# A change to a kernel

A Trainium2 kernel in Tile. Each change is traced through the code before it is run; then its result is given, and at the end why.

## The inputs

From the reference program:

~~~python
kernel_name = 'mk_gps_d2_gnn_r8_627e7e'
~~~

The reference program's inputs, by name, type and shape:

~~~text
x: float32 [1250, 512]
src: int32 [40000]
dst: int32 [40000]
edge_attr_64: float32 [40000, 64]
L0_gnn_W_l: float32 [512, 512]
L0_gnn_b_l: float32 [512]
L0_gnn_W_r: float32 [512, 512]
L0_gnn_gamma: float32 [512]
L0_gnn_beta: float32 [512]
L0_mix_W_qk: float32 [1024, 512]
L0_ffn_attn_norm_w: float32 [512]
L0_ffn_wq: float32 [512, 512]
L0_ffn_wk: float32 [512, 512]
L0_ffn_wv: float32 [512, 512]
L0_ffn_wo: float32 [512, 512]
L0_ffn_ffn_norm_w: float32 [512]
L0_ffn_router_w: float32 [512, 8]
L0_ffn_w1: float32 [8, 512, 2048]
L0_ffn_w2: float32 [8, 2048, 512]
L1_gnn_u: float32 [1, 16]
L1_gnn_W1: float32 [576, 1024]
L1_gnn_b1: float32 [1024]
L1_gnn_W2: float32 [1024, 512]
L1_gnn_b2: float32 [512]
L1_mix_w_qkv: float32 [512, 1536]
L1_mix_proj_mat: float32 [8, 64, 64]
L1_mix_w_proj: float32 [512, 512]
L1_mix_b_proj: float32 [512]
L1_ffn_router_w: float32 [512, 8]
L1_ffn_w1: float32 [8, 512, 256]
L1_ffn_b1: float32 [8, 256]
L1_ffn_w2: float32 [8, 256, 512]
L1_ffn_b2: float32 [8, 512]
~~~

## The kernel

This version passes the check below. Parts that the changes do not touch are left out, as marked.

~~~python
import contextlib
import numpy as np
import concourse.bass as bass
import concourse.tile as tile
from concourse import mybir
F32 = mybir.dt.float32
F32R = mybir.dt.float32r
F16 = mybir.dt.float16
BF16 = mybir.dt.bfloat16
I32 = mybir.dt.int32
U32 = mybir.dt.uint32
AF = mybir.ActivationFunctionType
OP = mybir.AluOpType
AX = mybir.AxisListType
PSUM = bass.MemoryType.PSUM
DRAM = bass.MemoryType.DRAM
IND = bass.IndirectOffsetOnAxis
P = 125
NT = 10
N = P * NT
D = 512
KB = D // 128
CH = ((0, 500), (500, 500), (1000, 250))
NE = 40000
EG = 80
EJ = 4
EW = 38
EH = 8
# ... lines 29 to 34 stand in the diff
    def __init__(self, tc, I, out, caps0, caps1, upto=99, dump=None):
        self.tc, self.nc, self.I, self.out = tc, tc.nc, I, out
        self.caps0, self.caps1 = caps0, caps1
        self.upto, self.dump = upto, dump or {}
        self.n = 0
    def pool(self, name, bufs=1, side=None, space=None):
        kw = {} if space is None else {"space": space}
        if side is not None:
            kw["side"] = side
        if space is not DRAM:
            kw["reuse_waits"] = "tile"
        return self.tc.tile_pool(name=name, bufs=bufs, **kw)
    def nm(self, s):
        self.n += 1
        return f"{s}_{self.n}"
    def split(self, hi, lo, src, hi_eng="act", lo_eng="dve"):
        nc = self.nc
        if hi_eng == "act":
            nc.scalar.activation(hi, src, AF.Copy)
        elif hi_eng == "dve":
            nc.vector.tensor_copy(hi, src)
        else:
            nc.gpsimd.tensor_copy(hi, src)
        e = nc.vector if lo_eng == "dve" else nc.gpsimd
        e.tensor_tensor(lo, src, hi.bitcast(F32), op=OP.subtract)
    def rsqrt(self, pool, v, scale, eps, w, tag=""):
        nc, p = self.nc, v.shape[0]
        t = lambda s, d=F32: pool.tile([128, w], d, tag="rs" + tag + s, name=self.nm("rs" + s))[:p]
        a, m, r, x, y = t("a"), t("m", I32), t("r", I32), t("x"), t("y")
        nc.vector.tensor_scalar(a, v, scale, eps, op0=OP.mult, op1=OP.add)
        nc.vector.tensor_scalar(m, a.bitcast(I32), 1, None, op0=OP.logical_shift_right)
        nc.vector.tensor_scalar(r, m, -1, 0x5F3759DF, op0=OP.mult, op1=OP.add)
        cur = r.bitcast(F32)
        for k in range(3):
            nxt = t(f"n{k}")
            nc.vector.tensor_tensor(x, cur, cur, op=OP.mult)
            nc.vector.scalar_tensor_tensor(y, x, -0.5, a, op0=OP.mult, op1=OP.mult)
            nc.vector.scalar_tensor_tensor(nxt, y, 1.5, cur, op0=OP.add, op1=OP.mult)
            cur = nxt
        return cur
    def load_w(self, raw_pool, pool, src, m, tag, dma=None, lo_eng="dve", hi_eng="act", kb=KB, raw_tag="wraw"):
        nc = self.nc
        hi = pool.tile([128, kb, m], F32R, tag=tag + "h", name=self.nm(tag + "h"))
        lo = pool.tile([128, kb, m], F32R, tag=tag + "l", name=self.nm(tag + "l"))
        for k in range(kb):
            raw = raw_pool.tile([128, m], F32, tag=raw_tag, name=self.nm(raw_tag))
            (dma or nc.sync).dma_start(raw, src[:, k, :])
            self.split(hi[:, k, :], lo[:, k, :], raw, lo_eng=lo_eng, hi_eng=hi_eng)
        return hi, lo
    def mm3(self, out, terms, start=True, stop=True):
        nc = self.nc
        seq = []
        for (ah, al), (bh, bl) in terms:
            seq += [(ah, bh), (ah, bl), (al, bh)]
        for i, (a, b) in enumerate(seq):
            nc.tensor.matmul(out, a, b, start=start and i == 0, stop=stop and i == len(seq) - 1)
# ... lines 91 to 93 left out
    def emit(self):
        nc, tc = self.nc, self.tc
        with contextlib.ExitStack() as es:
            self.const = es.enter_context(self.pool("const"))
            self.dram = es.enter_context(self.pool("dram", space=DRAM))
            c = self.const
            self.ident = c.tile([128, 128], F32, name="ident")
            nc.sync.dma_start(self.ident, self.I["ident"])
            C = self.C = {}
# ... lines 103 to 106 left out
            self.rdeg = self.dram.tile([1, N], F32, name="rdeg")
            self.B = self.dram.tile([EH * N, D + 4], F32, name="B")
            self.layer0()
    def layer0(self):
# ... lines 111 to 116 stand in the diff
                right = contextlib.ExitStack()
                pN = right.enter_context(self.pool("l0n", side="right"))
                self.xN = (pN.tile([P, NT, D], F32R, name="xNh"), pN.tile([P, NT, D], F32R, name="xNl"))
                pA = right.enter_context(self.pool("l0a", side="right"))
                self.A = pA.tile([P, N * NT], F16, name="A")
                self.front(pA)
                pM = e2.enter_context(self.pool("l0m"))
# ... lines 124 to 140 stand in the diff
            if "x2" in self.dump:
                nc.sync.dma_start(self.dump["x2"], self.acc)
            self.refill(self.B, max(self.caps1))
            self.edge_general()
            self.layer1()
    def edges(self, pA, one, wk, ps):
        nc, tc, I, ident = self.nc, self.tc, self.I, self.ident
# ... lines 148 to 150 left out
        tmp = ep.enter_context(self.pool("fre", side="right"))
        t = lambda s, w=P * EJ: tmp.tile([EG, w], F32, name="e" + s)
        sf, df, sh, sl, dr, ky, st = t("sf"), t("df"), t("sh"), t("sl"), t("dr"), t("ky"), t("st", 4)
# ... lines 154 to 159 left out
        nc.vector.tensor_reduce(st[:, 0:1], df, AX.X, OP.min)
        nc.vector.tensor_reduce(st[:, 1:2], df, AX.X, OP.max)
        nc.vector.tensor_scalar(st[:, 0:1], st[:, 0:1], float(N - EW), None, op0=OP.min)
        nc.vector.tensor_tensor(st[:, 2:3], st[:, 1:2], st[:, 0:1], op=OP.subtract)
        nc.vector.tensor_scalar(st[:, 3:4], st[:, 0:1], float(NT), None, op0=OP.mult)
        nc.vector.tensor_scalar(dr, df, st[:, 0:1], None, op0=OP.subtract)
        nc.vector.tensor_scalar(sh, sf, 1.0 / P, -62.0 / P, op0=OP.mult, op1=OP.add)
        nc.vector.tensor_scalar(sh, sh, MAGIC, None, op0=OP.add)
        nc.vector.tensor_scalar(sh, sh, MAGIC, None, op0=OP.subtract)
        nc.vector.scalar_tensor_tensor(sl, sh, -float(P), sf, op0=OP.mult, op1=OP.add)
        nc.vector.scalar_tensor_tensor(ky, dr, float(NT), sh, op0=OP.mult, op1=OP.add)
# ... lines 171 to 173 left out
        self.drd = self.dram.tile([P, EJ * EG], F32, name="drd")
# ... lines 175 to 177 left out
        for v, dst in ((ky, kyT), (sl, slT), (dr, drT)):
            pt = ps.tile([P, EJ, EG], F32, tag="mm", name=self.nm("pe"))
# ... lines 180 to 191 left out
        def group(g, psh):
# ... lines 193 to 200 left out
            with tc.issue_after(adds[-3].ins) if len(adds) > 2 else contextlib.nullcontext():
                at = nc.vector.value_load(base10[:, g:g + 1], min_val=0, max_val=(N - EW) * NT)
# ... lines 203 to 205 left out
    def front(self, pA):
        nc, tc, I = self.nc, self.tc, self.I
        A, ident, xT, xN = self.A, self.ident, self.xT, self.xN
        es = contextlib.ExitStack()
        one = es.enter_context(self.pool("fr1", bufs=1))
        wk = es.enter_context(self.pool("frw", bufs=2))
# ... lines 212 to 218 left out
        ph = contextlib.ExitStack()
        ph1 = [ph.enter_context(self.pool("frk", bufs=2)), ph.enter_context(self.pool("frk1"))]
        mv = one.tile([P, NT, 2], F32, name="mv")
        x = {}
        def norm(h):
            for i in range(5 * h, 5 * h + 5):
                x[i] = wk.tile([P, D], F32, tag="x", bufs=5, name=self.nm("x"))
                nc.sync.dma_start(x[i], I["x"][i * P:(i + 1) * P, :])
                s6 = wk.tile([P, 6], F32, tag="s6", name=self.nm("s6"))
                nc.vector.bn_stats(s6, x[i])
                nc.vector.bn_aggr(mv[:, i, :], s6)
            r = self.rsqrt(wk, mv[:, 5 * h:5 * h + 5, 1], 1.0, 1e-5, 5)
            for k in range(5):
                i = 5 * h + k
                xn = ph1[0].tile([P, D], F32, tag="xn", bufs=3, name=self.nm("xn"))
                nc.vector.tensor_scalar(xn, x[i], mv[:, i, 0:1], r[:, k:k + 1], op0=OP.subtract, op1=OP.mult)
                self.split(xN[0][:, i, :], xN[1][:, i, :], xn)
                pt = psm.tile([128, KB, P], F32, tag="mm", name=self.nm("tp"))
                for kb in range(KB):
                    nc.tensor.transpose(pt[:, kb, :], xn[:, kb * 128:(kb + 1) * 128], ident[:P, :P])
                s = slice(i * P, (i + 1) * P)
                self.split(xT[0][:, :, s], xT[1][:, :, s], pt)
# ... lines 241 to 247 left out
        W = {}
# ... lines 249 to 251 left out
        def mixk(i):
# ... lines 253 to 258 left out
            kh = ph1[0].tile([P, D], F32R, tag="kh", name=self.nm("kh"))
            kl = ph1[0].tile([P, D], F32R, tag="kl", name=self.nm("kl"))
# ... lines 261 to 268 left out
        def kvout():
            ps1 = psm.tile([128, KB, 2], F32, tag="mm", name="ksum")
# ... lines 271 to 313 left out
        def turn():
            ph.close()
            ph1[:] = [None, es.enter_context(self.pool("frq1"))]
            weights("q")
# ... lines 318 to 329 left out
    def neighbours(self, pA, mT):
        nc, tc, I = self.nc, self.tc, self.I
        A, xN = self.A, self.xN
        Av = A.rearrange("p (d s) -> p s d", s=NT)
        with contextlib.ExitStack() as es:
# ... lines 335 to 337 left out
            ps = es.enter_context(self.pool("psa", bufs=4, space=PSUM))
# ... lines 339 to 372 left out
    def general(self, mT, flag):
        nc, tc = self.nc, self.tc
        rv = nc.values_load(flag, min_val=0, max_val=1)
        BK, NB = 250, 8
        with contextlib.ExitStack() as es:
# ... lines 378 to 380 left out
            ps = es.enter_context(self.pool("psge", space=PSUM))
# ... lines 382 to 392 left out
            W = BK * NB // NT
            acc = one.tile([P, W, NT], F32, name="gacc")
            rd = one.tile([128, W], F32, name="grd")
            for o in list(range(0, N - W, W)) + [N - W]:
# ... lines 397 to 420 left out
                nc.scalar.dma_start(self.rdeg[:, o:o + W], rd[0:1, :])
                for m in range(KB):
                    w = slice(m * 128, (m + 1) * 128)
                    pt = ps.tile([128, W], F32, tag="m", name="gpm")
                    for k in range(2):
                        for s in range(NT):
                            nc.tensor.matmul(pt, self.xN[k].bitcast(F32)[:, s, w], acc[:, :, s],
                                             start=k == 0 and s == 0, stop=k == 1 and s == NT - 1)
                    a32 = wk.tile([128, W], F32, name="ga32")
                    nc.vector.tensor_tensor(a32, pt, rd, op=OP.mult)
                    self.split(mT[0][:, m, o:o + W], mT[1][:, m, o:o + W], a32)
    def gnn0(self, mT, hT):
        nc, tc, I, xT, ident = self.nc, self.tc, self.I, self.xT, self.ident
        with contextlib.ExitStack() as es:
            one = es.enter_context(self.pool("g01"))
            wk = es.enter_context(self.pool("g0w", bufs=2))
            ps = es.enter_context(self.pool("psg", bufs=4, space=PSUM))
            vec = one.tile([128, 3, KB], F32, name="gvec")
            nc.sync.dma_start(vec, I["gnn0v"])
            Wl = self.load_w(wk, one, I["wl"], D, "wl")
            Wr = self.load_w(wk, one, I["wr"], D, "wr")
            for m in range(KB):
                w = slice(m * 128, (m + 1) * 128)
                st = wk.tile([128, 3, 6], F32, tag="bst", name=self.nm("bst"))
                for c, (o, n) in enumerate(CH):
                    pt = ps.tile([128, 500], F32, tag="g", name=self.nm("g"))[:, :n]
                    self.mm3(pt, [((Y[0][:, kb, w], Y[1][:, kb, w]), (X[0][:, kb, o:o + n], X[1][:, kb, o:o + n]))
                                  for Y, X in ((Wr, xT), (Wl, mT)) for kb in range(KB)])
                    h = hT[:, m, o:o + n]
                    nc.scalar.activation(h, pt, AF.Relu, bias=vec[:, 0, m:m + 1])
                    nc.vector.bn_stats(st[:, c, :], h)
                mv = wk.tile([128, 2], F32, tag="bmv", name=self.nm("bmv"))
                nc.vector.bn_aggr(mv, st)
                r = self.rsqrt(wk, mv[:, 1:2], 1.0, 1e-5, 1)
                g = wk.tile([128, 2], F32, tag="bg", name=self.nm("bg"))
                nc.vector.tensor_tensor(g[:, 0:1], r, vec[:, 1, m:m + 1], op=OP.mult)
                nc.vector.tensor_tensor(g[:, 1:2], mv[:, 0:1], g[:, 0:1], op=OP.mult)
                nc.vector.tensor_tensor(g[:, 1:2], vec[:, 2, m:m + 1], g[:, 1:2], op=OP.subtract)
# ... lines 459 to 471 stand in the diff
            for o in range(0, NT, 2):
                ids = range(o, min(o + 2, NT))
# ... lines 474 to 480 stand in the diff
                        nc.tensor.transpose(pt[:, m * 128:(m + 1) * 128], hT[:, m, rows], ident)
                    nc.vector.tensor_tensor(r, pt, r, op=OP.add)
                    nc.sync.dma_start(acc[rows, :], r)
                    if "x1" in self.dump:
                        nc.sync.dma_start(self.dump["x1"][rows, :], r)
                    s6 = wk.tile([P, 6], F32, tag="s6", name=self.nm("s6"))
                    nc.vector.bn_stats(s6, r)
                    nc.vector.bn_aggr(mv[:, i, :], s6)
                    xs[i] = r
                rs = self.rsqrt(wk, mv[:, o:o + k, 1], 1.0, 1e-5, k)
                v = wk.tile([P, 2, 2], F32, tag="v", name=self.nm("v"))
                nc.vector.tensor_tensor(v[:, 0, :k], rs, rs, op=OP.mult)
                nc.vector.tensor_tensor(v[:, 0, :k], v[:, 0, :k], mv[:, o:o + k, 1], op=OP.mult)
# ... lines 494 to 502 stand in the diff
                        nc.tensor.transpose(pt[:, (i - o) * P:(i - o + 1) * P], ts[i][:, kb * 128:(kb + 1) * 128], ident[:P, :P])
                    h, l = (U[q][kb // 2][:, kb % 2, o * P:(o + k) * P] for q in range(2))
# ... lines 505 to 541 stand in the diff
                nc.vector.tensor_tensor(b[:, :, :X], pt[:, :4, X:], bc(cs[:, 1, i, :X], X), op=OP.mult)
                nc.vector.tensor_tensor(b[:, :, X:], pt[:, :4, :X], bc(cs[:, 1, i, X:], X), op=OP.mult)
                v = d["v"]
                for h in range(2):
# ... lines 546 to 562 stand in the diff
                mx = wk.tile([P, 10], F32, tag="mx", bufs=6, name=self.nm("mx"))
                for c, o in enumerate(range(0, n, CW)):
# ... lines 565 to 574 stand in the diff
                if k > 1:
                    nc.vector.tensor_reduce(mx[:, 3:4], mx[:, :k], AX.X, OP.max)
# ... lines 577 to 583 stand in the diff
                    nc.vector.tensor_reduce(mx[:, 8:9], mx[:, 5:5 + k], AX.X, OP.add)
                nc.vector.reciprocal(mx[:, 9:10], mx[:, 8:9] if k > 1 else mx[:, 5:6])
                return p, mx[:, 9:10]
# ... lines 587 to 598 stand in the diff
                            if full or not (a == 1 and b == 0):
                                u = (j + a) % 4 * P
                                nc.tensor.transpose(tp[:, a, b, :], ps[b][(j + a) // 4][:, u:u + P], ident[:P, :P])
                    if full:
                        self.split(ph, pl, tp)
                    else:
                        nc.gpsimd.memset(ph.bitcast(F32)[:, 1, 0, :], 0.0)
                        nc.gpsimd.memset(pl.bitcast(F32)[:, 1, 0, :], 0.0)
                        self.split(ph[:, 0], pl[:, 0], tp[:, 0])
                        self.split(ph[:, 1, 1], pl[:, 1, 1], tp[:, 1, 1])
                    for a in range(2):
                        for k, x in enumerate((ph, pl)):
                            nc.tensor.matmul(o, v[:, j + a, h, :], x[:, a].rearrange("p b c -> p (b c)"),
                                             start=j == 0 and a == 0 and k == 0, stop=j == last and a == 1 and k == 1)
                nc.scalar.activation(acc[main, :], o[other, :], AF.Copy)
                nc.vector.tensor_tensor(acc[main, :], o[main, :], acc[main, :], op=OP.add)
            def finish(hp, q, acc, rs):
# ... lines 616 to 645 stand in the diff
            nxt = first(0)
# ... lines 647 to 687 stand in the diff
        with self.pool("fill") as p:
            z = p.tile([116, D + 4], F32, name="z")
            nc.gpsimd.memset(z[:, :D], 0.0)
            nc.gpsimd.memset(z[:, D:], FAR)
            for e in range(EH):
                r = -(-most // 116)
                dst = self.B[e * N:e * N + 116 * r, :].rearrange("(p r) d -> p r d", r=r)
                nc.scalar.dma_start(dst, z.unsqueeze(1).to_broadcast([116, r, D + 4]))
    def refill(self, rows, most):
        nc = self.nc
        with self.pool("fill2") as p:
            z = p.tile([116, 4], F32, name="z2")
            nc.gpsimd.memset(z, FAR)
            for e in range(EH):
                r = -(-most // 116)
                dst = self.B[e * N:e * N + 116 * r, D:].rearrange("(p r) d -> p r d", r=r)
                nc.scalar.dma_start(dst, z.unsqueeze(1).to_broadcast([116, r, 4]))
    def moe(self, rt, caps, w1, w2, nf, fb, gelu, dst, bias=None, side=None):
        nc, tc, ident = self.nc, self.tc, self.ident
        CM = max(caps)
        _, ers = nc.values_load_multi_w_load_instructions(rt.erI, engines=[mybir.EngineType.SP], min_val=0, max_val=EH - 1)
        with contextlib.ExitStack() as es:
            wk = es.enter_context(self.pool("mow", bufs=2))
            psY = es.enter_context(self.pool("psY", space=PSUM))
            psH = es.enter_context(self.pool("psH", bufs=2, space=PSUM))
            psT = es.enter_context(self.pool("psX", bufs=2, space=PSUM))
            def piece(src, er, f, shape, name):
                raw = wk.tile([128, fb * D], F32, tag="raw", bufs=3, name=self.nm("raw"))
                nc.sync.dma_start(raw, src[bass.ds(er * nf + f, 1)].rearrange("o p x -> (o p) x"))
                p = [wk.tile([128, fb * D], F32R, tag="w" + h, bufs=3, name=self.nm(name + h)) for h in "hl"]
                self.split(p[0], p[1], raw)
                return [q.rearrange("p (a b) -> p a b", a=shape) for q in p]
            E = {}
            fillers = side(wk, psT) if side else []
            def take(r):
                er, cap = ers[r], caps[r]
                d = E[r] = dict(ts=[(o, min(128, cap - o)) for o in range(0, cap, 128)], gates=[], mine=[])
                X = d["X"] = [wk.tile([128, KB, CM], F32R, tag="x" + h, name=self.nm("x" + h)) for h in "hl"]
                for o, n in d["ts"]:
                    xr = wk.tile([128, D + 4], F32, tag="xr", bufs=4, name=self.nm("xr"))
                    nc.sync.dma_start(xr[:n], self.B[bass.ds(er * N + o, n), :])
                    tp = psT.tile([128, KB, 128], F32, tag="t", name=self.nm("xt"))
# ... lines 730 to 744 left out
            def hidden(r, f):
                d, cap, X = E[r], caps[r], E[r]["X"]
                A = piece(w1, ers[r], f, KB, "w1")
                d["w2"] = d.get("w2", {})
                d["w2"][f] = piece(w2, ers[r], f, fb, "w2")
                hT = [wk.tile([128, fb, CM], F32R, tag="h" + h, name=self.nm("h" + h)) for h in "hl"]
# ... lines 751 to 779 left out
            def give(r):
                d = E.pop(r)
                for (o, n), (gt, tk) in zip(d["ts"], d["gates"]):
                    tp = psT.tile([128, D], F32, tag="t", name=self.nm("yt"))
# ... lines 784 to 811 left out
    def overflow(self, rt, caps, w1, w2, nf, fb, gelu, dst, bias):
        nc, tc, C, ident = self.nc, self.tc, self.C, self.ident
        rv = nc.values_load(rt.flag, min_val=0, max_val=1)
        K = -(-(N - min(caps)) // P)
        with contextlib.ExitStack() as es:
# ... lines 817 to 819 left out
            ps = es.enter_context(self.pool("psov", bufs=2, space=PSUM))
# ... lines 821 to 827 left out
            want, at, on = (one.tile(W3, F32, name="ov" + s) for s in ("w", "a", "o"))
# ... lines 829 to 838 left out
            load = lambda t, w, engines, top: nc.values_load(flat(t)[:, bass.ds(w, 1)], engines=engines, min_val=0, max_val=top)
            with tc.For_i(0, EH * K, K) as ek:
# ... lines 841 to 846 left out
                with tc.For_i(0, K, 1) as k:
                    with tc.If(load(onI, ek + k, mybir.ALL_ENGINES, 1) > 0):
# ... lines 849 to 865 left out
                        uT = one.tile([128, KB, P], F32, name="ovu")
                        tp = ps.tile([128, KB, P], F32, tag="t", name="ovt")
# ... lines 868 to 872 left out
                        for f in range(nf):
# ... lines 874 to 877 left out
                            for q in range(fb):
                                ph = ps.tile([128, P], F32, tag="h", name="ovhp")
# ... lines 880 to 901 left out
    def edge_sums(self, wk, ps):
        nc, tc, I = self.nc, self.tc, self.I
# ... lines 904 to 912 left out
        def group(g):
            k = g % 2
            if k == 0:
                raw = wk.tile([P, 2 * EJ, 64], F32, tag="er", bufs=2, name=self.nm("er"))
# ... lines 917 to 924 left out
            with tc.issue_after(adds[-3].ins) if len(adds) > 2 else contextlib.nullcontext():
                at = nc.vector.value_load(self.baseI[:, g:g + 1], min_val=0, max_val=N - EW)
# ... lines 927 to 930 left out
        nc, tc, I, sT = self.nc, self.tc, self.I, self.sT
# ... lines 932 to 967 left out
    def layer1(self):
        nc, tc, I, ident, acc = self.nc, self.tc, self.I, self.ident, self.acc
        with contextlib.ExitStack() as es:
# ... lines 971 to 980 left out
            raw = lambda: wk.tile([128, D], F32, tag="raw", name=n_("raw"))
# ... lines 982 to 1013 left out
            S = [big.tile([128, N], F32R, name="S" + s) for s in "hl"]
            for o, n in CH:
                rd = wk.tile([128, 500], F32, tag="xs", bufs=4, name=n_("rd"))[:, :n]
# ... lines 1017 to 1031 left out
                    xs[i] = wk.tile([P, D], F32, tag="xs", bufs=4, name=n_("xs"))
# ... lines 1033 to 1104 left out
                    r = wk.tile([P, D], F32, tag="xs", bufs=4, name=n_("xs"))
# ... lines 1106 to 1110 left out
            rt = self.rt1 = Router(self, 1, I["rw1"])
            for c, (o, n) in enumerate(CH):
# ... lines 1113 to 1121 left out
                for b in range(o // P, (o + n) // P, 2):
# ... lines 1123 to 1144 left out
                        x3 = xs[i] = wk.tile([P, D], F32, tag="xs", bufs=4, name=n_("xs"))
# ... lines 1146 to 1153 left out
                    rs = self.rsqrt(wk, mv2[:, :, 1], 1.0, 1e-5, 2)
                    for i in (b, b + 1):
# ... lines 1156 to 1159 left out
                        uT = [so[:, k] for k in range(2)]
                        rt.tile(i, row, uT, wk, pst, psm, "m")
            rt.ranks(self.caps1, wk, psm, "m")
        self.moe(rt, self.caps1, I["moe1w1"], I["moe1w2"], 1, 2, AF.Gelu_apprx_tanh, self.out, bias=I["moe1b"])
class Router:
    def __init__(self, g, k, rw):
        nc, c, name = g.nc, g.const, f"r{k}"
        self.g, self.k = g, k
        t = lambda s, shape, d=F32: c.tile(shape, d, tag="rt" + s, name=name + s)
        self.w = [t("w" + s, [128, KB, EH], F32R) for s in "hl"]
        raw = t("raw", [128, KB, EH])
        nc.sync.dma_start(raw, rw)
        g.split(self.w[0], self.w[1], raw)
        self.acc = [t(f"acc{k}", [P, EH], BF16) for k in range(2)]
# ... lines 1174 to 1180 left out
    def tile(self, i, row, uT, wk, psT, ps1, pg="o"):
        g, nc, C = self.g, self.g.nc, self.g.C
        tp = psT.tile([128, KB, P], F32, tag="t", name=g.nm("rtp"))
        for kb in range(KB):
            nc.tensor.transpose(tp[:, kb, :], row[:, kb * 128:(kb + 1) * 128], g.ident[:P, :P])
        g.split(uT[0], uT[1], tp)
        pl = ps1.tile([P, EH], F32, tag=pg, name=g.nm("lg"))
        g.mm3(pl, [((uT[0][:, kb, :], uT[1][:, kb, :]), (self.w[0][:, kb, :], self.w[1][:, kb, :])) for kb in range(KB)])
        t = lambda s, shape, d=F32: wk.tile(shape, d, tag="r" + s, bufs=2, name=g.nm("r" + s))
        lg, m8, i8 = t("lg", [P, EH]), t("m8", [P, EH]), t("i8", [P, EH], U32)
        nc.vector.tensor_copy(lg, pl)
        nc.vector.max(m8, lg)
        nc.vector.max_index(i8, m8, lg)
        ix, gt, at, ri = t("ix", [P, 2]), t("gt", [P, 2]), t("at", [P, 2]), t("ri", [P, 2], I32)
        nc.vector.tensor_copy(ix, i8[:, :2])
        oh = t("oh", [P, 2, EH])
        nc.vector.tensor_tensor(oh, C["iota"][:P, :EH].unsqueeze(1).to_broadcast([P, 2, EH]),
                                ix.unsqueeze(2).to_broadcast([P, 2, EH]), op=OP.is_equal)
        sel = t("sel", [P, EH], BF16)
        nc.vector.tensor_tensor(sel, oh[:, 0, :], oh[:, 1, :], op=OP.add)
        pp = ps1.tile([P, EH], F32, tag=pg, name=g.nm("pp"))
        old, new = self.acc[i % 2], self.acc[(i + 1) % 2]
        nc.tensor.matmul(pp, C["tri"], sel, start=True, stop=False)
        nc.tensor.matmul(pp, C["one"][:, :P], old, start=False, stop=True)
        nc.vector.tensor_tensor(new, old, sel, op=OP.add)
        nc.vector.tensor_tensor(oh, oh, pp.unsqueeze(1).to_broadcast([P, 2, EH]), op=OP.mult)
        nc.vector.tensor_reduce(at, oh, AX.X, OP.add)
        nc.vector.scalar_tensor_tensor(ri, ix, float(N), at, op0=OP.mult, op1=OP.add)
        e2 = t("e2", [P, 2])
        nc.vector.tensor_tensor(e2[:, 0:1], m8[:, 1:2], m8[:, 0:1], op=OP.subtract)
        nc.scalar.activation(e2[:, 0:1], e2[:, 0:1], AF.Exp)
        nc.vector.tensor_scalar(e2[:, 1:2], e2[:, 0:1], 1.0, None, op0=OP.add)
        nc.vector.reciprocal(gt[:, 0:1], e2[:, 1:2])
        nc.vector.tensor_tensor(gt[:, 1:2], e2[:, 0:1], gt[:, 0:1], op=OP.mult)
        nc.gpsimd.tensor_copy(row[:, D:D + 1], C["tok"][:, i:i + 1])
        nc.gpsimd.tensor_copy(row[:, D + 1:D + 3], gt)
        nc.gpsimd.tensor_copy(row[:, D + 3:D + 4], ix[:, 0:1])
        for k in range(2):
            s = nc.gpsimd.indirect_dma_start(out=g.B[:, :], out_offset=IND(ap=ri[:, k:k + 1], axis=0), in_=row,
                                             in_offset=None)
            for q in self.scat:
                g.tc.declare_no_dep(s.ins, q.ins, reason="each row goes to a place of its own")
            self.scat.append(s)
    def ranks(self, caps, wk, ps1, pg="o"):
        g, nc, C = self.g, self.g.nc, self.g.C
        t = lambda s, shape: wk.tile(shape, F32, tag="k" + s, bufs=1, name=g.nm("k" + s))
        pc = ps1.tile([128, EH], F32, tag=pg, name=g.nm("pc"))
        nc.tensor.matmul(pc, C["one"], self.acc[NT % 2], start=True, stop=True)
        key, cm, cr = t("key", [128, EH]), t("cm", [128, EH, EH]), t("cr", [128, EH])
        iota = C["iota"][:, :EH]
        B3 = [128, EH, EH]
        b1 = lambda a: a.unsqueeze(1).to_broadcast(B3)
        b2 = lambda a: a.unsqueeze(2).to_broadcast(B3)
        nc.vector.tensor_copy(self.cnt, pc)
        nc.vector.scalar_tensor_tensor(key, self.cnt, float(EH), iota, op0=OP.mult, op1=OP.subtract)
        nc.vector.tensor_tensor(cm, b1(key), b2(key), op=OP.is_gt)
        nc.vector.tensor_reduce(self.rank, cm, AX.X, OP.add)
        r1 = t("r1", B3)
        nc.vector.tensor_tensor(r1, b1(self.rank), b2(iota), op=OP.is_equal)
        nc.vector.tensor_tensor(cm, r1, b1(iota), op=OP.mult)
        nc.vector.tensor_reduce(self.er, cm, AX.X, OP.add)
        nc.vector.tensor_copy(self.erI, self.er[0:1, :])
        nc.vector.tensor_tensor(cm, r1, b1(self.cnt), op=OP.mult)
        nc.vector.tensor_reduce(cr, cm, AX.X, OP.add)
        nc.vector.tensor_tensor(cr, cr, C["caps"][:, self.k, :], op=OP.is_gt)
        nc.vector.tensor_reduce(key[:, 0:1], cr, AX.X, OP.max)
        nc.vector.tensor_copy(self.flag, key[0:1, 0:1])
def emit(tc, I, out, caps0, caps1, **kw):
    Gps(tc, I, out, caps0, caps1, **kw).emit()
def layout(inputs):
    f = {k: np.asarray(v) for k, v in inputs.items()}
    rows = lambda w: np.ascontiguousarray(w.reshape(-1, 128, w.shape[-1]).transpose(1, 0, 2))
# ... lines 1253 to 1256 left out
    a["ident"] = np.eye(128, dtype=np.float32)
    a["iota16"] = np.tile(np.concatenate([np.arange(P), np.arange(EW * NT)]).astype(np.float16), (P, 1))
    a["wqk"] = rows(f["L0_mix_W_qk"].T)
    a["wl"] = rows(f["L0_gnn_W_l"].T)
    a["wr"] = rows(f["L0_gnn_W_r"].T)
    cols = lambda v: v.reshape(-1, 128).T
    a["gnn0v"] = np.ascontiguousarray(np.stack([cols(f["L0_gnn_" + k]) for k in ("b_l", "gamma", "beta")], 1))
    a["normw"] = cols(f["L0_ffn_attn_norm_w"])
    half = lambda w: w.reshape(D, 8, 32, 2).transpose(0, 1, 3, 2).reshape(D, 4, 128)
    qkv = np.concatenate([half(f["L0_ffn_wq"]), half(f["L0_ffn_wk"]), f["L0_ffn_wv"].reshape(D, 4, 128)], 2)
    a["wqkv"] = qkv.reshape(KB, 128, 4, 384).transpose(1, 2, 0, 3)
    a["wo"] = rows(f["L0_ffn_wo"])
    a["rope"] = rope()
    a["ffnw"] = f["L0_ffn_ffn_norm_w"].reshape(1, D)
    a["rw0"] = rows(f["L0_ffn_router_w"])
    a.update(constants())
    a["ea"] = f["edge_attr_64"].reshape(EG // 4, 4 * EJ, P, 64).transpose(0, 2, 1, 3).reshape(EG // 4, P, -1)
    qkv = f["L1_mix_w_qkv"]
    a["l1q"], a["l1k"], a["l1v"] = rows(qkv[:, :D].T), rows(qkv[:, D:2 * D].T), rows(qkv[:, 2 * D:])
    a["proj"] = f["L1_mix_proj_mat"].reshape(KB, 2, 64, 64).transpose(1, 2, 0, 3)
    a["wp"], a["b2"], a["bp"] = rows(f["L1_mix_w_proj"]), f["L1_gnn_b2"].reshape(1, D), f["L1_mix_b_proj"].reshape(1, D)
    w1 = f["L1_gnn_W1"]
    a["w1"], a["w1e"] = rows(w1[:D]), np.concatenate([w1[D:], w1[D:]])[:, None, :]
    a["w2"], a["b1"] = rows(f["L1_gnn_W2"]), cols(f["L1_gnn_b1"])
    a["rw1"] = rows(f["L1_ffn_router_w"])
    a["moe1w1"] = f["L1_ffn_w1"].reshape(EH, KB, 128, 256).transpose(0, 2, 1, 3).reshape(EH, 128, 1024)
    a["moe1w2"] = f["L1_ffn_w2"].reshape(EH, 2, 128, D).transpose(0, 2, 1, 3).reshape(EH, 128, 1024)
    bc = lambda b: b.reshape(EH, -1, 128).transpose(0, 2, 1)
# ... lines 1285 to 1297 stand in the diff
    import jax.numpy as jnp
    inv = 1.0 / 10000.0 ** (jnp.arange(0, 64, 2, dtype=jnp.float32) / 64)
    ang = np.asarray(jnp.arange(N, dtype=jnp.float32)[:, None] * inv[None, :])
    c, s = (np.asarray(f(ang)).astype(np.float32) for f in (jnp.cos, jnp.sin))
    t = np.stack([np.concatenate([c, c], 1), np.concatenate([-s, s], 1)])
    return t.reshape(2, NT, P, 64).transpose(2, 0, 1, 3)
def kernel(**inputs):
# ... lines 1305 to 1308 left out
    I = {k: nc.dram_tensor("in_" + k, a.shape, mybir.dt.from_np(a.dtype), kind="ExternalInput").ap() for k, a in arrays.items()}
    out = nc.dram_tensor("out", (N, D), F32, kind="ExternalOutput").ap()
# ... lines 1311 to 1314 left out
~~~

## The check

Each version is built for the chip and then run in the instruction-level simulator with its race detector on. The run must end, and the outputs must be finite and agree with the reference within bounds. A version can fail by a data race, a semaphore race, a deadlock, NaN or inf, wrong values, a read of memory that it has not written, or a refusal by the build. The simulator fills memory that was never written with NaN and refuses most reads of bytes that still belong to an earlier tile. Tile gives a tile its slot at its first write; tiles of one tag take their slots in the order in which the code first writes them, while other ready work may be reordered; a deadlock over slots is found when the kernel is built. The race detector takes semaphore waits and drains, with what follows from them, as order. Queue order serves between TensorE's matmuls and transposes, except in the row-tile case below; on another engine it does not order a compute instruction's write after an earlier compute instruction's read, whatever the distance. It also counts as data races, when nothing orders them, two engines on one PSUM bank and 32-partition quadrant, reads included; two matmuls from different row tiles of one tiling mode into one bank and quadrant; and two Pool instructions in which different Q7 cores both read or both write the same 16 partitions, the cores being counted from each operand's start partition. A wait on an engine's compute instruction covers its earlier compute instructions. Most reads of SBUF or PSUM bytes last written under another tensor's name are refused, padding included.

## Change 1, to the kernel above

~~~diff
--- before.py
+++ after.py
@@ -29,6 +29,8 @@
 MAGIC = 12582912.0
 FAR = 1048576.0
 CAP = 512
+BS, BT, BM = 4, 2, 1
+BP, BH, BR = 7, 3, 1
 CAPS0 = (464, 400, 384, 336, 304, 288, 288, 272)
 CAPS1 = (480, 400, 384, 352, 320, 304, 288, 272)
 class Gps:
@@ -111,6 +113,7 @@
         nc, tc, I = self.nc, self.tc, self.I
         with contextlib.ExitStack() as es:
             acc = self.acc = self.dram.tile([N, D], F32, name="acc")
+            self.t0 = self.dram.tile([N, D], F32, name="t0d")
             with contextlib.ExitStack() as e2:
                 pT = e2.enter_context(self.pool("l0t"))
                 xT = self.xT = (pT.tile([128, KB, N], F32R, name="xTh"), pT.tile([128, KB, N], F32R, name="xTl"))
@@ -124,17 +127,17 @@
                 mT = (pM.tile([128, KB, N], F32R, name="mTh"), pM.tile([128, KB, N], F32R, name="mTl"))
                 self.neighbours(pA, mT)
                 right.close()
+                self.at1 = es.enter_context(self.pool("at1", side="right"))
+                self.prepare()
                 hp = contextlib.ExitStack()
                 pH = hp.enter_context(self.pool("l0h", side="right"))
                 hT = pH.tile([128, KB, N], F32, name="hT")
                 self.gnn0(mT, hT)
             slots = es.enter_context(self.pool("slots", bufs=12))
-            hp2 = es.enter_context(self.pool("l0hh"))
-            H = self.H = hp2.tile([P, NT, D], F32, name="H")
-            U = self.pre0(hT, H, slots)
+            U = self.pre0(hT, slots)
             hp.close()
             self.fill(self.B, max(self.caps0 + self.caps1))
-            self.attention(U, H, slots)
+            self.attention(U, slots)
         with contextlib.ExitStack() as es:
             self.edge = es.enter_context(self.pool("edge"))
             self.moe(self.rt0, self.caps0, I["moe0w1"], I["moe0w2"], 4, 4, AF.Gelu, self.acc[:, :], side=self.edge_sums)
@@ -459,13 +462,13 @@
                 for o, n in CH:
                     h = hT[:, m, o:o + n]
                     nc.scalar.activation(h, h, AF.Identity, scale=g[:, 0:1], bias=g[:, 1:2])
-    def pre0(self, hT, H, slots):
+    def pre0(self, hT, slots):
         nc, tc, I, ident, acc = self.nc, self.tc, self.I, self.ident, self.acc
         U = [[slots.tile([128, 2, N], F32R, tag="s", name=f"u{k}{h}") for h in range(2)] for k in range(2)]
         with contextlib.ExitStack() as es:
             one = es.enter_context(self.pool("p01", side="right"))
             wk = es.enter_context(self.pool("p0w", bufs=2, side="right"))
-            ps = es.enter_context(self.pool("psp", bufs=3, space=PSUM))
+            ps = es.enter_context(self.pool("psp", bufs=2, space=PSUM))
             w = one.tile([128, KB], F32, name="nw")
             nc.sync.dma_start(w, I["normw"])
             mv = one.tile([P, NT, 2], F32, name="mv0")
@@ -474,7 +477,7 @@
                 k, xs, ts = len(ids), {}, {}
                 for i in ids:
                     rows = slice(i * P, (i + 1) * P)
-                    r = wk.tile([P, D], F32, tag="x1", bufs=4, name=self.nm("x1"))
+                    r = wk.tile([P, D], F32, tag="x1", bufs=3, name=self.nm("x1"))
                     nc.sync.dma_start(r, acc[rows, :])
                     pt = ps.tile([P, D], F32, tag="t", name=self.nm("gt"))
                     for m in range(KB):
@@ -494,9 +497,11 @@
                 r2 = self.rsqrt(wk, v[:, 0, :k], 1.0, 1e-5, k, "b")
                 for i in ids:
                     q = i - o
-                    nc.vector.tensor_scalar(H[:, i, :], xs[i], mv[:, i, 0:1], rs[:, q:q + 1], op0=OP.subtract, op1=OP.mult)
-                    ts[i] = wk.tile([P, D], F32, tag="t0", bufs=4, name=self.nm("t0"))
-                    nc.scalar.activation(ts[i], H[:, i, :], AF.Copy, scale=r2[:, q:q + 1])
+                    h = wk.tile([P, D], F32, tag="h0", bufs=3, name=self.nm("h0"))
+                    nc.vector.tensor_scalar(h, xs[i], mv[:, i, 0:1], rs[:, q:q + 1], op0=OP.subtract, op1=OP.mult)
+                    nc.scalar.dma_start(self.t0[i * P:(i + 1) * P, :], h)
+                    ts[i] = wk.tile([P, D], F32, tag="t0", bufs=3, name=self.nm("t0"))
+                    nc.scalar.activation(ts[i], h, AF.Copy, scale=r2[:, q:q + 1])
                 for kb in range(KB):
                     pt = ps.tile([128, 2 * P], F32, tag="u", name=self.nm("ut"))[:, :k * P]
                     for i in ids:
@@ -505,37 +510,41 @@
                     nc.scalar.activation(h, pt, AF.Copy, scale=w[:, kb:kb + 1])
                     nc.vector.scalar_tensor_tensor(l, pt, w[:, kb:kb + 1], h.bitcast(F32), op0=OP.mult, op1=OP.subtract)
         return U
-    def attention(self, U, H, slots):
+    def prepare(self):
+        nc, I, one = self.nc, self.I, self.at1
+        self.cs = one.tile([P, 2, NT, 64], F32, name="cs")
+        nc.sync.dma_start(self.cs, I["rope"])
+        self.mask, self.id16 = (one.tile([P, P], BF16, name=n) for n in ("mask", "id16"))
+        nc.sync.dma_start(self.mask, I["causal"])
+        nc.sync.dma_start(self.id16, I["ident16"])
+        self.pair = {}
+        self.load_pair(0)
+    def load_pair(self, hp):
+        self.pair[hp] = dict(W=self.load_w(self.at1, self.at1, self.I["wqkv"][:, hp], 384, "wa", raw_tag="waraw"))
+    def attention(self, U, slots):
         nc, tc, I, ident = self.nc, self.tc, self.I, self.ident
         HP, DH = 4, 64
         CW = 4 * P
+        cs, pair = self.cs, self.pair
         with contextlib.ExitStack() as es:
-            one = es.enter_context(self.pool("at1", side="right"))
+            one = self.at1
+            left = es.enter_context(self.pool("atl"))
+            aT = left.tile([128, HP, N], F32, name="aT")
             wk = es.enter_context(self.pool("atw", bufs=2, side="right"))
-            psS = es.enter_context(self.pool("psS", bufs=4, space=PSUM))
-            psT = es.enter_context(self.pool("psT", bufs=2, space=PSUM))
-            ps1 = es.enter_context(self.pool("ps1", bufs=1, space=PSUM))
-            cs = one.tile([P, 2, NT, DH], F32, name="cs")
-            nc.sync.dma_start(cs, I["rope"])
-            mask = one.tile([P, P], F32, name="mask")
-            nc.sync.dma_start(mask, I["causal"])
-            pair = {}
-            def load(hp):
-                W = self.load_w(wk, one, I["wqkv"][:, hp], 6 * DH, "wa", raw_tag="waraw")
-                pair[hp] = dict(W=W, **{n: slots.tile([128, 2, N] if n != "v" else [P, NT, 2, 128], F32R, tag="s",
-                                                      name=f"{n}{hp}") for n in ("q", "kh", "kl", "v")})
-            def load_o(hp):
-                raw = wk.tile([128, D], F32, tag="P", bufs=6, name=self.nm("wor"))
-                nc.sync.dma_start(raw, I["wo"][:, hp, :])
-                w = pair[hp]["wo"] = [one.tile([128, D], F32R, tag="wo" + s, name=self.nm("wo" + s)) for s in "hl"]
-                self.split(w[0], w[1], raw)
+            psS = es.enter_context(self.pool("psS", bufs=BS, space=PSUM))
+            psT = es.enter_context(self.pool("psT", bufs=BT, space=PSUM))
+            psM = es.enter_context(self.pool("psM", bufs=BM, space=PSUM))
+            psO = es.enter_context(self.pool("psO", bufs=8 - BS - BT - BM, space=PSUM))
+            def open_pair(hp):
+                pair[hp].update({n: slots.tile([128, 2, N] if n != "v" else [P, NT, 2, 128], F32R, tag="s", name=f"{n}{hp}")
+                                 for n in ("q", "kh", "kl", "v")})
             def project(hp, i):
                 d, t = pair[hp], slice(i * P, (i + 1) * P)
-                pt = ps1.tile([P, 6, DH], F32, tag="m", name=self.nm("pj"))
+                pt = psM.tile([P, 6, DH], F32, tag="m", name=self.nm("pj"))
                 self.mm3(pt, [((U[0][kb // 2][:, kb % 2, t], U[1][kb // 2][:, kb % 2, t]),
                                (d["W"][0][:, kb, :], d["W"][1][:, kb, :])) for kb in range(KB)])
-                a = wk.tile([P, 4, DH], F32, tag="ra", name=self.nm("ra"))
-                b = wk.tile([P, 4, DH], F32, tag="rb", name=self.nm("rb"))
+                a = one.tile([P, 4, DH], F32, tag="ra", bufs=2, name=self.nm("ra"))
+                b = one.tile([P, 4, DH], F32, tag="rb", bufs=2, name=self.nm("rb"))
                 X = DH // 2
                 bc = lambda ap, w: ap.unsqueeze(1).to_broadcast([P, 4, w])
                 nc.vector.tensor_tensor(a, pt[:, :4, :], bc(cs[:, 0, i, :], DH), op=OP.mult)
@@ -546,17 +555,19 @@
                     hi, lo = slice(h * DH, h * DH + DH), slice((1 - h) * DH, (1 - h) * DH + DH)
                     self.split(v[:, i, h, hi], v[:, i, h, lo], pt[:, 4 + h, :])
                 nc.gpsimd.tensor_tensor(a, a, b, op=OP.add)
-                g = wk.tile([P, 3, 2, 2, DH], F32R, tag="rg", bufs=1, name=self.nm("rg"))
+                g = one.tile([P, 3, 2, 2, DH], F32R, tag="rg", bufs=BR, name=self.nm("rg"))
                 nc.scalar.activation(g[:, 0, :, 0, :], a[:, 0:2, :], AF.Copy)
                 nc.gpsimd.tensor_tensor(g[:, 0, :, 1, :], a[:, 0:2, :], g.bitcast(F32)[:, 0, :, 0, :], op=OP.subtract)
                 kk = a[:, 2:4, :].unsqueeze(2).to_broadcast([P, 2, 2, DH])
                 nc.scalar.activation(g[:, 1], kk, AF.Copy)
                 nc.gpsimd.tensor_tensor(g[:, 2], kk, g.bitcast(F32)[:, 1], op=OP.subtract)
-                for n, name in enumerate(("q", "kh", "kl")):
-                    tp = psT.tile([128, 2, P], F32, tag="t", name=self.nm("qt"))
-                    for h in range(2):
-                        nc.tensor.transpose(tp[:, h, :], g.bitcast(F32)[:, n, h, :, :].rearrange("p a b -> p (a b)"), ident[:P, :P])
-                    nc.scalar.activation(d[name][:, :, t], tp, AF.Copy)
+                def turn():
+                    for n, name in enumerate(("q", "kh", "kl")):
+                        tp = psT.tile([128, 2, P], F32, tag="t", name=self.nm("qt"))
+                        for h in range(2):
+                            nc.tensor.transpose(tp[:, h, :], g.bitcast(F32)[:, n, h, :, :].rearrange("p a b -> p (a b)"), ident[:P, :P])
+                        nc.scalar.activation(d[name][:, :, t], tp, AF.Copy)
+                return turn
             def scores(hp, h, i):
                 d, n = pair[hp], (i + 1) * P
                 blocks = []
@@ -565,10 +576,11 @@
                     e = min(o + CW, n)
                     w = e - o + (e - o) % 2
                     S = psS.tile([P, CW], F32, tag="S", name=self.nm("S"))
-                    for k, name in enumerate(("kh", "kl")):
-                        nc.tensor.matmul(S[:, :w], d["q"][:, h, i * P:(i + 1) * P], d[name][:, h, o:o + w], start=k == 0, stop=k == 1)
+                    q = d["q"][:, h, i * P:(i + 1) * P]
+                    nc.tensor.matmul(S[:, :w], q, d["kh"][:, h, o:o + w], start=True, stop=False)
                     if e == n:
-                        nc.vector.tensor_tensor(S[:, e - o - P:e - o], S[:, e - o - P:e - o], mask, op=OP.add)
+                        nc.tensor.matmul(S[:, e - o - P:e - o], self.id16, self.mask, start=False, stop=False)
+                    nc.tensor.matmul(S[:, :w], q, d["kl"][:, h, o:o + w], start=False, stop=True)
                     nc.vector.tensor_reduce(mx[:, c:c + 1], S[:, :e - o], AX.X, OP.max)
                     blocks.append((S, e - o))
                 k = len(blocks)
@@ -577,7 +589,7 @@
                 nc.vector.tensor_scalar(mx[:, 4:5], mx[:, 3:4] if k > 1 else mx[:, 0:1], -0.125, None, op0=OP.mult)
                 p = []
                 for c, (S, w) in enumerate(blocks):
-                    t = wk.tile([P, CW], F32, tag="P", bufs=6, name=self.nm("P"))
+                    t = wk.tile([P, CW], F32, tag="P", bufs=BP, name=self.nm("P"))
                     nc.scalar.activation(t[:, :w], S[:, :w], AF.Exp, bias=mx[:, 4:5], scale=0.125, accum_out=mx[:, 5 + c:6 + c])
                     p.append(t)
                 if k > 1:
@@ -587,12 +599,12 @@
             def values(hp, h, q, ps, acc):
                 v, main = pair[hp]["v"], slice(h * DH, h * DH + DH)
                 other = slice((1 - h) * DH, (1 - h) * DH + DH)
-                o = ps1.tile([128, 2 * P], F32, tag="o", name=self.nm("o"))
+                o = psO.tile([128, 2 * P], F32, tag="o", name=self.nm("o"))
                 last = 2 * q
                 for j in range(0, 2 * q + 2, 2):
                     tp = psT.tile([P, 2, 2, P], F32, tag="t", name=self.nm("pt"))
-                    ph = wk.tile([P, 2, 2, P], F32R, tag="ph", bufs=3, name=self.nm("ph"))
-                    pl = wk.tile([P, 2, 2, P], F32R, tag="pl", bufs=3, name=self.nm("pl"))
+                    ph = wk.tile([P, 2, 2, P], F32R, tag="ph", bufs=BH, name=self.nm("ph"))
+                    pl = wk.tile([P, 2, 2, P], F32R, tag="pl", bufs=BH, name=self.nm("pl"))
                     full = j < last
                     for a in range(2):
                         for b in range(2):
@@ -616,30 +628,31 @@
                 tp = psT.tile([128, 2 * P], F32, tag="t", name=self.nm("rt"))
                 for b in range(2):
                     nc.tensor.transpose(tp[:, b * P:(b + 1) * P], rs[b].rearrange("p a b -> p (a b)"), ident[:P, :P])
-                nc.vector.tensor_tensor(acc, acc, tp, op=OP.mult)
-                at = [wk.tile([128, 2 * P], F32R, tag="at" + s, name=self.nm("at" + s)) for s in "hl"]
-                self.split(at[0], at[1], acc, lo_eng="pool")
-                w = pair[hp]["wo"]
-                for b in range(2):
-                    i, t = 2 * q + b, slice(b * P, (b + 1) * P)
-                    pt = ps1.tile([P, D], F32, tag="m", name=self.nm("wo"))
-                    self.mm3(pt, [((at[0][:, t], at[1][:, t]), w)])
-                    nc.vector.tensor_tensor(H[:, i, :], pt, H[:, i, :], op=OP.add)
-            load(0)
+                nc.vector.tensor_tensor(aT[:, hp, 2 * q * P:(2 * q + 2) * P], acc, tp, op=OP.mult)
             items = [(hp, q, h) for hp in range(HP) for q in range(5) for h in range(2)]
+            open_pair(0)
             todo = [(0, i) for i in range(NT)]
+            turns, later = [], []
             st = {}
+            def some(n):
+                for _ in range(n):
+                    if todo:
+                        turns.append(project(*todo.pop(0)))
+            def turn_all():
+                while turns:
+                    turns.pop(0)()
             def first(n):
                 hp, q, h = items[n]
                 while todo and todo[0] <= (hp, 2 * q + 1):
-                    project(*todo.pop(0))
+                    some(1)
+                turn_all()
                 if h == 0:
                     st["rs"] = [wk.tile([P, 2, DH], F32, tag="rs", bufs=4, name=self.nm("rs")) for b in range(2)]
                     st["acc"] = wk.tile([128, 2 * P], F32, tag="oa", name=self.nm("oa"))
                 ps = []
                 for b in range(2):
                     p, r = scores(hp, h, 2 * q + b)
-                    nc.vector.tensor_copy(st["rs"][b][:, h, :], r.to_broadcast([P, DH]))
+                    nc.gpsimd.tensor_copy(st["rs"][b][:, h, :], r.to_broadcast([P, DH]))
                     ps.append(p)
                 return ps, st["acc"], st["rs"]
             post = None
@@ -647,41 +660,66 @@
             for n, (hp, q, h) in enumerate(items):
                 if q == 0 and h == 0:
                     if hp + 1 < HP:
-                        load(hp + 1)
+                        self.load_pair(hp + 1)
+                        open_pair(hp + 1)
                         todo += [(hp + 1, i) for i in range(NT)]
-                    load_o(hp)
-                    if hp + 1 == HP:
-                        post = self.ffn0_in(H, slots, wk, ps1, psT)
+                    else:
+                        post = self.ffn0_in(aT, slots, wk, psM, psT, later)
+                some(1)
                 cur = nxt
                 if n + 1 < len(items):
                     nxt = first(n + 1)
-                if todo:
-                    project(*todo.pop(0))
                 values(hp, h, q, cur[0], cur[1])
+                for k, u in [z for z in later if z[0] <= n]:
+                    u()
+                later[:] = [z for z in later if z[0] > n]
                 if h == 1:
                     finish(hp, q, cur[1], cur[2])
                     if post:
-                        post(2 * q)
-            self.rt0.ranks(self.caps0, wk, ps1)
-    def ffn0_in(self, H, slots, wk, ps1, psT):
+                        post(n, 2 * q)
+            for k, u in later:
+                u()
+            self.rt0.ranks(self.caps0, wk, psM, "m")
+    def ffn0_in(self, aT, slots, wk, psM, psT, later):
         nc, I, acc = self.nc, self.I, self.acc
         fw = slots.tile([P, D], F32, tag="s", name="fw")
         nc.sync.dma_start(fw, I["ffnw"].to_broadcast([P, D]))
+        wraw = slots.tile([128, KB, D], F32, tag="s", name="woraw")
+        nc.sync.dma_start(wraw, I["wo"])
+        wo = [slots.tile([128, KB, D], F32R, tag="s", name="wo" + s) for s in "hl"]
+        for k in range(KB):
+            self.split(wo[0][:, k], wo[1][:, k], wraw[:, k])
         rt = self.rt0 = Router(self, 0, I["rw0"])
-        def pair(o):
+        def pair(n, o):
+            at = slots.tile([128, 2, KB, 2 * P], F32R, tag="s", name=self.nm("at"))
+            self.split(at[:, 0], at[:, 1], aT[:, :, o * P:(o + 2) * P], lo_eng="pool")
+            H = slots.tile([P, 2, D], F32, tag="s", name=self.nm("H"))
+            t = slice(o * P, (o + 2) * P)
+            nc.sync.dma_start(H, self.t0[t, :].rearrange("(k p) d -> p k d", p=P))
             rows = slots.tile([P, 2, D + 4], F32, tag="s", name=self.nm("rows"))
             sq = wk.tile([P, 2], F32, tag="sq", name=self.nm("sq"))
-            for k in range(2):
-                h, t = H[:, o + k, :], slice((o + k) * P, (o + k + 1) * P)
+            def out(k):
+                pt = psM.tile([P, D], F32, tag="m", name=self.nm("wo"))
+                s = slice(k * P, (k + 1) * P)
+                self.mm3(pt, [((at[:, 0, hp, s], at[:, 1, hp, s]), (wo[0][:, hp], wo[1][:, hp])) for hp in range(KB)])
+                h, t = H[:, k, :], slice((o + k) * P, (o + k + 1) * P)
+                nc.vector.tensor_tensor(h, pt, h, op=OP.add)
                 if "attn0" in self.dump:
                     nc.sync.dma_start(self.dump["attn0"][t, :], h)
                 nc.gpsimd.dma_start(acc[t, :], h, accum_op=OP.add)
                 nc.scalar.activation(rows[:, k, :D], h, AF.Square, accum_out=sq[:, k:k + 1])
-            rs = self.rsqrt(wk, sq, 1.0 / D, 1e-5, 2)
-            for k in range(2):
-                nc.vector.scalar_tensor_tensor(rows[:, k, :D], H[:, o + k, :], rs[:, k:k + 1], fw, op0=OP.mult, op1=OP.mult)
+            def norm():
+                out(0)
+                out(1)
+                rs = self.rsqrt(wk, sq, 1.0 / D, 1e-5, 2)
+                for k in range(2):
+                    nc.vector.scalar_tensor_tensor(rows[:, k, :D], H[:, k, :], rs[:, k:k + 1], fw, op0=OP.mult, op1=OP.mult)
+            def choose(k):
                 uT = slots.tile([128, 2, KB, P], F32R, tag="s", name=self.nm("uT"))
-                rt.tile(o + k, rows[:, k, :], (uT[:, 0], uT[:, 1]), wk, psT, ps1)
+                rt.tile(o + k, rows[:, k, :], (uT[:, 0], uT[:, 1]), wk, psT, psM, "m")
+            later.append((n + 1, norm))
+            later.append((n + 2, lambda: choose(0)))
+            later.append((n + 3, lambda: choose(1)))
         return pair
     def fill(self, rows, most):
         nc = self.nc
@@ -1285,13 +1323,13 @@
     a["moe1b"] = np.concatenate([bc(f["L1_ffn_b1"]), bc(f["L1_ffn_b2"])], 2)
     a["moe0w1"] = f["L0_ffn_w1"].reshape(EH, KB, 128, 4, 512).transpose(0, 3, 2, 1, 4).reshape(EH * 4, 128, 2048)
     a["moe0w2"] = f["L0_ffn_w2"].reshape(EH, 4, 4, 128, D).transpose(0, 1, 3, 2, 4).reshape(EH * 4, 128, 2048)
-    a["causal"] = np.triu(np.full((P, P), -1e9, np.float32), 1)
     return {k: np.ascontiguousarray(v) for k, v in a.items()}
 def constants():
     import ml_dtypes
     b = ml_dtypes.bfloat16
     full = lambda v, p: np.tile(np.asarray(v, np.float32).reshape(1, -1), (p, 1))
     return {"c_iota": full(np.arange(EH), 128), "c_tri": np.triu(np.ones((P, P), np.float32), 1).astype(b),
+            "causal": np.triu(np.full((P, P), -2.0 ** 30, np.float32), 1).astype(b), "ident16": np.eye(P, dtype=np.float32).astype(b),
             "c_one": np.ones((P, 128), b), "c_caps": full([CAPS0, CAPS1], 128).reshape(128, 2, EH),
             "iota32": full(np.arange(EW), P), "iota250": full(np.arange(250), P), "c_tok": np.arange(N, dtype=np.float32).reshape(NT, P).T}
 def rope():
~~~

### Trace

**Step 1. The diff, hunk by hunk.**
- Constants: BS, BT, BM = 4, 2, 1 and BP, BH, BR = 7, 3, 1.
- `layer0`: new DRAM tile `t0`; pool `at1` opened before `gnn0`; `prepare()` called there; SBUF `H` removed.
- `pre0`: `psp` goes to 2 buffers; `x1` goes from 4 to 3; new tag `h0`; `h` goes to DRAM `t0`.
- `prepare`/`load_pair` load rope, bf16 mask, bf16 identity and pair weights into `at1`.
- `attention`: new pools `atl` (aT), `psM`, `psO`; `wo` is no longer loaded per pair; `ra`, `rb`, `rg` move to `at1`.
- `project` returns a closure `turn`; `turn_all` runs the closures.
- `scores`: the mask is added by a bf16 matmul inside the group.
- `values`/`finish`: `o` goes to `psO`; `finish` writes `aT` and no longer projects.
- Main loop: `some(1)` runs before `first`; a list `later` delays work.
- `ffn0_in`: tag "s" of `slots` now also takes `woraw`, `woh`, `wol`, `at` and `H`, besides `fw`, `rows` and `uT`.
- `layout`: `causal` becomes bf16 -2^30; `ident16` is added.

**Step 2. PSUM banks.** `psO` has `bufs=8 - BS - BT - BM` = 1. The sum 4+2+1+1 is 8 banks. `S` is [P,500] fp32, 2000 bytes, one bank; `pt` of `psM` is at most 512 fp32, one bank. In `pre0`, tags "t" and "u" take 2 each, so 4 banks. The counts fit.

**Step 3. SBUF in attention.** `slots`: 12 x 10240 = 122880 bytes. `at1`: cs 5120, weights 12288, raw 1536, ra/rb 4096, rg 3072, masks 500, about 26.6 KB. aT is 20000. `atw`: P 14000, ph and pl 12000, rs 2048, oa 2000, and small tiles. The sum is about 200,000 against about 212,800 usable per partition, plus `const`, whose lines are partly left out. No overflow shows.

**Step 4. Mask matmul.** `nc.tensor.matmul(S[:, e - o - P:e - o], self.id16, self.mask, start=False, stop=False)` adds id16.T @ mask = mask, row query, column key. It follows the `kh` matmul with start=True on the same bank, and the PSUM page of the Trainium skill says that a matmul without `first_mm` adds where the bit is set; the columns lie inside 0..w. For i=0, e-o=125 and w=126, so the mask covers 0..125. Adding -2^30 before `kl` swamps only masked entries, whose exp is 0. Values stay right.

**Step 5. Columns read past the written part.** For i=0, `kh` column 125 is read. `first(0)` runs `some(1)` while the head is at most (0,1), then `turn_all()`, so tile 1 is transposed first. For i=8, n=1125, w at o=1000 is 126, and tile 9 is in place before (hp,4,0). Covered.

**Step 6. `t0`.** `nc.scalar.dma_start(self.t0[i * P:(i + 1) * P, :], h)` writes all 10 row blocks in `pre0`; `H` reads `self.t0[t, :]` in layer 0's last pair. Tile tracks this DRAM tile as RAW. The view `(k p) d -> p k d` is on the DRAM side, so no SBUF partition rule is broken.

**Step 7. Projections by hand.** `first(0)` performs (0,0) and (0,1). Each trip then does one `some(1)`: n=0 does (0,2), n=7 does (0,9), n=8 does (1,0), n=9 does (1,1). After trip n, n+3 are done. `first(n + 1)` needs 10hp+2q+2 of them, and n+1 = 10hp+2q+h, so the while loop never forces more. Thus n=28 does (3,0), n=30 does (3,2), n=31 does (3,3), n=32 does (3,4), n=33 does (3,5), and (3,9), the fortieth, comes at n=37. Every projection reads all four `U` tiles (`U[0][kb // 2]`, `U[1][kb // 2]`, kb 0..3). So `U` holds four "s" slots until n=37.

**Step 8. Slots of tag "s" around n=30.** Pair 3's v, q, kh, kl are first written from n=28 and take the four slots pair 1 left after n=19. Pair 2's scores end at `first(29)` and its values at n=29, so four slots come free. At n=30 `ffn0_in` first writes `fw`, `woraw`, `woh` and `wol`. Live: U 4 + pair 3 4 + these 4 = 12. After the splits, `woraw` is released: one slot free.

**Step 9. n=31.** `post(31, 0)` writes `at`, which takes `woraw`'s slot. All 12 are held again. Next in code order is `nc.sync.dma_start(H, ...)`. Which holder can go before `H` arrives?
- `fw`, `woh` and `wol` serve every later pair, so no.
- Pair 3's tiles serve scores and values through the last items, so no.
- `U` needs project (3,9).
- `at` needs the matmuls of both `out(0)` and `out(1)`.

**Step 10. Can `at` go?** `norm` is queued at n+1=32. `out(0)` takes the only `psM` bank: `pt = psM.tile([P, D], F32, tag="m", ...)`, and its matmuls can run. The bank is released only after `nc.vector.tensor_tensor(h, pt, h, op=OP.add)`, which reads `H`. `out(1)` needs the same bank (BM=1) for its matmuls. So `at` waits on `H`, and `H` waits on a slot.

**Step 11. Can `U` go?** `project` also takes `psM` tag "m". In code order the tag is written by project (3,4) (`some(1)` of n=32), then `out(0)` and `out(1)` (the `later` work of n=32), then project (3,5) at n=33. Tiles of one tag are first written in that order, so (3,5)..(3,9) sit behind `out(0)`'s bank, which waits on `H`. Reordering other ready work cannot pass this. `U` is not released.

**Step 12. Does anything break the cycle?** Pair 3's v needs `values` to n=39, and scores of q=3 and q=4 need projections that are blocked. The old code asked only for `fw`, `rows` and `uT` here, which three rotating slots served without holding `psM`. Now the cycle is closed: `H` → a slot → `at` or `U` → `psM` → the add with `H`.

**Step 13. Weighing.** PSUM, visible space, the mask and `t0` show no fault. The slot cycle follows from constants 12 and 1 and from the code order, so it binds on every schedule, and it is found while the kernel is built, before any run. Hidden lines do not touch `slots` or `psM`. The forecast is a deadlock over slots, in the first pair of `ffn0_in`.

Verdict before the run: it deadlocks (chance of passing: 6 in 100).

### Result

The version deadlocked.

~~~text
DeadlockException: Deadlock detected!
Tile r1acc0_22831 (needed by I-22833, InstMemset from kernel.py::1212) is waiting for a slot of tag 'rtacc0' of pool 'const' (bufs=1); all of that tag's slots are held by r0acc0_11097.
Tile r1wh_22825 (needed by I-22829, InstActivation from kernel.py::55) is waiting for a slot of tag 'rtwh' of pool 'const' (bufs=1); all of that tag's slots are held by r0wh_11091.
Tile H_1887_11277 (needed by I-11278, InstDMACopy from kernel.py::698) is waiting for a slot of tag 's' of pool 'slots' (bufs=12); all of that tag's slots are held by at_1886_11274, fw_11077, kh3_9849, kl3_9850, q3_9848, u00_6688, u01_6689, u10_6690, u11_6691, v3_9851, woh_11081, wol_11082.
Tile wo_1911_11391 (needed by I-11392, InstMatmult from kernel.py::92) is waiting for a slot of tag 'm' of pool 'psM' (bufs=1); all of that tag's slots are held by wo_1910_11375.
If the tiles on a line above must be live at the same time, raise bufs= for their tag or give some of them another tag.
  line 1349, in kernel: with tile.TileContext(nc, schedule_with_timeline_sim=True) as tc:
~~~

## Trying a fix

Steps 7 to 12 found it: H_1887 waits for tag 's', whose 12 holders include at_1886 and u00 to u11; wo_1911 waits on wo_1910's psM bank. Finishing pair 3's eight remaining projections and turns before ffn0_in frees four slots; a thirteenth buffer costs scarce SBUF.

~~~diff
--- before.py
+++ after.py
@@ -665,4 +665,7 @@
                         todo += [(hp + 1, i) for i in range(NT)]
                     else:
+                        while todo:
+                            some(1)
+                            turn_all()
                         post = self.ffn0_in(aT, slots, wk, psM, psT, later)
                 some(1)
~~~

After n=30 the permanent holders are pair 3's four tiles, fw, woh and wol: seven of 12. The other five cover at, H, rows and uT in code order. Each turn follows its projection, so the single rg buffer also rotates. Space and bank counts stay unchanged. The remaining risk is a race, a wrong value or a hidden-line fault that the deadlock masked. Chance of passing: 80 in 100.

The patched version passed the check.

The pass confirms that this order removes the slot cycle and that the new mask, `t0` and bank layout hold in the simulator; it was not run on a chip. The patch cures the fault for the check. It gives up the spread of pair 3's last eight projections, one per item, over its scores and values; everything else in the change stays. No other place needing the same mend shows in the printed lines.

## Why change 1 failed

The rule comes from the check: a tile takes its slot at its first write, and tiles of one tag are first written in code order, so ready work of another tag may overtake but work behind a blocked tile of the same tag may not. Before the change, `H` lay whole in its own pool, and `fw`, `rows` and `uT` were the only tiles of tag "s" that `ffn0_in` wrote. The add that released the bank of the `wo` product read that `H`, so it waited for no slot of tag "s".

On a chip. The build stops while the instructions are being ordered, so no program exists and nothing reaches a chip.

The trace in hindsight. The forecast was right, by the real cause. Steps 8 to 11 decided it, and they hold. Step 12 is loose: `fw` stays for every later pair, so the three rotating slots of the old code served `rows` and `uT`. Step 13's "Hidden lines do not touch `slots` or `psM`" can be checked: both are local names, handed only to code that is printed. Step 3 rested partly on left-out `const` lines; the patched version, with the same pools and buffer counts, was built and passed, so the space sufficed.

To carry over. When a change adds tiles to a shared tag while long-lived tiles of that tag await later work, list the holders at the new tile's first write, and check that at least one of them can be released without that new tile, following also the waits through full tags of other pools, such as a one-buffer PSUM tag.
